# A change to a kernel

A Trainium2 kernel in raw Bass. Each change is traced through the code before it is run; then its result is given, and at the end why.

## The inputs

From the reference program:

~~~python
kernel_name = 'mk_gnn_preln_d1_gnn_r16_14283c'
_drawn_inputs = setup_inputs
def setup_inputs(seed: int=0):
    np.random.seed(seed)
    _w = jnp.asarray
    def _rec_inputs():
        import jax
        import jax.numpy as jnp
        _gk = jax.random.key(seed)
        x = -0.000202 + 1 * jax.random.normal(jax.random.fold_in(_gk, 1), (6250, 128), jnp.float32)
        src = jax.random.randint(jax.random.fold_in(_gk, 2), (200000,), 0, 6250, jnp.int32)
        dst = jnp.minimum((6250 * jax.random.uniform(jax.random.fold_in(_gk, 3), (200000,)) ** 2.0).astype(jnp.int32), 99999)
        _o = jnp.argsort(dst, stable=True)
        src = src[_o]
        dst = dst[_o]
        return (x, src, dst)
    x, src, dst = _rec_inputs()
    def _L0_gnn_setup():
        import jax, jax.numpy as jnp
        import numpy as np
        N = 3125
        E = 50000
        DIN = 128
        H = 256
        DOUT = 128
        NEG_SLOPE = 0.01
        def _lin(key, din, dout):
            return jax.random.normal(key, (din, dout), jnp.float32) * (1.0 / np.sqrt(din))
        def _sage_conv(x, src, dst, Wl, bl, Wr):
            agg = jax.ops.segment_max(x[src], dst, num_segments=x.shape[0])
            agg = jnp.where(jnp.isfinite(agg), agg, 0.0)
            return agg @ Wl + bl + x @ Wr
        key = jax.random.key(seed)
        ks = jax.random.split(key, 10)
        return {'x': jax.random.normal(ks[0], (N, DIN), jnp.float32), 'edge_index': jax.random.randint(ks[1], (2, E), 0, N, dtype=jnp.int64), 'Wl1': _lin(ks[2], DIN, H), 'bl1': jnp.zeros((H,), jnp.float32), 'Wr1': _lin(ks[3], DIN, H), 'Wl2': _lin(ks[4], H, H), 'bl2': jnp.zeros((H,), jnp.float32), 'Wr2': _lin(ks[5], H, H), 'Wl3': _lin(ks[6], H, DOUT), 'bl3': jnp.zeros((DOUT,), jnp.float32), 'Wr3': _lin(ks[7], H, DOUT)}
    _L0_gnn_all = _L0_gnn_setup()
    _L0_gnn_in = {k: v for k, v in _L0_gnn_all.items() if k in ('Wl1', 'bl1', 'Wr1', 'Wl2', 'bl2', 'Wr2', 'Wl3', 'bl3', 'Wr3')}
    del _L0_gnn_all
    return {'x': x, 'src': src, 'dst': dst, 'L0_gnn_Wl1': _L0_gnn_in['Wl1'], 'L0_gnn_bl1': _L0_gnn_in['bl1'], 'L0_gnn_Wr1': _L0_gnn_in['Wr1'], 'L0_gnn_Wl2': _L0_gnn_in['Wl2'], 'L0_gnn_bl2': _L0_gnn_in['bl2'], 'L0_gnn_Wr2': _L0_gnn_in['Wr2'], 'L0_gnn_Wl3': _L0_gnn_in['Wl3'], 'L0_gnn_bl3': _L0_gnn_in['bl3'], 'L0_gnn_Wr3': _L0_gnn_in['Wr3']}
def setup_inputs(seed=0):
    import zlib
    import numpy as np
    out = dict(_drawn_inputs(seed))
    spreads = {'L0_gnn_bl1': (0.0, 0.27), 'L0_gnn_bl2': (0.0, 0.1), 'L0_gnn_bl3': (0.0, 0.285)}
    factors = {}
    for name, (base, spread) in spreads.items():
        noise = np.random.default_rng([zlib.crc32(name.encode()), seed]).standard_normal(out[name].shape)
        drawn = base * np.exp(spread * noise) if base else spread * noise
        out[name] = jnp.asarray(drawn.astype(out[name].dtype))
    for name, factor in factors.items():
        out[name] = (out[name] * factor).astype(out[name].dtype)
    return out
~~~

## The kernel

This version passes the check below. Parts that the changes do not touch are left out, as marked.

~~~python
from contextlib import ExitStack
import concourse.bass as bass
from concourse import mybir
ALU = mybir.AluOpType
ACT = mybir.ActivationFunctionType
AXIS = mybir.AxisListType
F32 = mybir.dt.float32
BF16 = mybir.dt.bfloat16
# ... lines 9 to 21 stand in the diff
DMA = 16
LOWEST = -3.4028234663852886e38
TOP_EXPONENT = 0x7F000000
SLOPE = 0.01
EPS = 1e-5
NO_NODE = 1 << 20
TILE_MASK = 0x7FFFFF80
def gnn_program(nc, x, src, dst, weights, out):
# ... lines 30 to 52 stand in the diff
        return [b for b in range(BLOCKS) if width(b, last)]
    LANDED = [DMA * ((STEPS - 1) * BLOCK_COLS + width(b, True)) for b in range(BLOCKS)]
    LOGGED = [DMA * (STEPS - 1 + (width(b, True) > 0)) for b in range(BLOCKS)]
    tables = [nc.dram_tensor(f"features_{l}", (NODES, s[0]), F32).ap() for l, s in enumerate(shapes)]
    widths = sorted({s[0] for s in shapes})
    logs = {w: nc.dram_tensor(f"running_max_log_{w}", (LOG_ROWS, w), F32).ap() for w in widths}
    with ExitStack() as ctx:
        def sb(name, shape, dt=F32):
            return ctx.enter_context(nc.sbuf_tensor(name, shape, dt))
        def ps(name, shape, dt=F32):
            return ctx.enter_context(nc.psum_tensor(name, shape, dt))
        def sem(name):
            return ctx.enter_context(nc.semaphore(name))
        ring = sb("ring", [P, RING_COLS * F_MAX])
# ... lines 67 to 75 stand in the diff
        restart_all = edges[:, 1, :].bitcast(F32)
        restart = restart_all[:, 0:COLS]
# ... lines 78 to 89 stand in the diff
            wl_sb.append(sb(f"wl{l}", [P, k // P, n]))
# ... lines 91 to 93 left out
        lane = sb("lane", [P, 2 * P])
# ... lines 95 to 99 left out
        next_first = sb("next_first", [P, CHAINS], I32)
# ... lines 101 to 103 left out
        joins = sb("joins", [P, CHAINS])
# ... lines 105 to 114 stand in the diff
        std = sb("std", [P, TILES])
        rstd = sb("rstd", [P, TILES])
        shift = sb("shift", [P, TILES])
        eps = sb("eps", [P, 1])
# ... lines 119 to 130 stand in the diff
        finite = [sb(f"finite{b}", [P, 2 * F_MAX], I32) for b in range(3)]
        z_sum = [sb(f"z_sum{b}", [P, 2 * F_MAX]) for b in range(3)]
        h_out = [sb(f"h_out{k}", [P, 2 * F_MAX]) for k in range(STORES)]
# ... lines 134 to 144 stand in the diff
        stats_done, var_done, std_done, norm_ready = (
            sem("stats_done"), sem("var_done"), sem("std_done"), sem("norm_ready"))
        h0_scaled, h0_rest_done = sem("h0_scaled"), sem("h0_rest_done")
        h0_done, h0_stored, empty_stored = sem("h0_done"), sem("h0_stored"), sem("empty_stored")
# ... lines 149 to 158 stand in the diff
        in_loaded = [sem(f"in_loaded{b}") for b in range(2)]
        in_turned, in_copied, own_mm, own_done = (
            sem("in_turned"), sem("in_copied"), sem("own_mm"), sem("own_done"))
        carry_turned, join_step, incoming_ready, incoming_turned = (
            sem("carry_turned"), sem("join_step"), sem("incoming_ready"), sem("incoming_turned"))
        patch_landed, patched, patch_stored = sem("patch_landed"), sem("patched"), sem("patch_stored")
        ends_open = sem("ends_open")
# ... lines 166 to 173 stand in the diff
        BINS = NODES + 1
# ... lines 175 to 189 left out
        sort_placed, sort_v, sort_open = sem("sort_placed"), sem("sort_v"), sem("sort_open")
        assert 2 * COLS * DMA < 1 << 16
        sort_bins, sort_done = sem("sort_bins"), sem("sort_done")
# ... lines 193 to 201 stand in the diff
            w = shapes[l][0]
            body = logs[w][0:P * COLS, :].rearrange("(p c) f -> p (c f)", p=P)
# ... lines 204 to 214 left out
        def _(pool):
# ... lines 216 to 271 left out
            for l, (w, _n) in enumerate(shapes):
# ... lines 273 to 277 left out
                def gather(i, first, last):
                    for b in used_blocks(last):
# ... lines 280 to 282 left out
                        pool.sem_inc(gathers_open, 1)
                        for u in range(width(b, last)):
                            c = b * BLOCK_COLS + u
# ... lines 286 to 292 stand in the diff
                with pool.Fori(1 if l == 0 else 0, STEPS - 1) as i:
                    gather(i, False, False)
                gather(STEPS - 1, False, True)
                for b in range(BLOCKS):
                    pool.wait_ge(logged[b], LOGGED[b] * (l + 1))
                pool.wait_ge(prep_done, PREP)
                for h in range(CHAINS):
                    pool.indirect_dma_start(
# ... lines 301 to 313 stand in the diff
                for t in range(TILES):
                    pool.indirect_dma_start(
# ... lines 316 to 319 left out
        def _(dve):
# ... lines 321 to 335 left out
            dve.tensor_scalar(ident[:, :], lane[:, 0:P], part[:, 0:1], None, ALU.is_equal).then_inc(const_done, 1)
            dve.tensor_scalar(node[:, 0, :], lane[:, 0:TILES], float(P), part[:, 0:1],
                              ALU.mult, ALU.add).then_inc(const_done, 1)
# ... lines 339 to 344 stand in the diff
            def statistics(s):
# ... lines 346 to 419 left out
            with dve.If(dve.value_load(unsorted[0:1, 0:1], min_val=0, max_val=1 << 24)):
# ... lines 421 to 432 left out
                with dve.Fori(0, COLS) as g:
                    sort_group(g, True)
# ... lines 435 to 470 stand in the diff
            dve.scalar_tensor_tensor(out=passes[:, :], in0=lead[:, :], scalar=float(RUN),
# ... lines 472 to 486 stand in the diff
                dve.tensor_scalar(diag[:, 1, h, :], ident[:, :], passes[:, h:h + 1], None,
                                  ALU.mult).then_inc(join_diag, 1)
            dve.wait_ge(join_spread, 1)
            dve.tensor_scalar(join_row[:, :, :].rearrange("p a b -> p (a b)"), carry_ps[:, 0:2 * RUNS],
# ... lines 491 to 574 stand in the diff
                    dve.tensor_tensor_scan(carry_scan[:, c, :], join_row[:, 1, :],
                                           carry_ps[:, c * RUNS:(c + 1) * RUNS], 0.0,
                                           ALU.add, ALU.max).then_inc(join_step, 1)
                for c in range(kc):
                    before = sum(s[0] for s in shapes[:l]) // P
# ... lines 580 to 587 stand in the diff
                                  ALU.max).then_inc(patched, 1)
# ... lines 589 to 601 left out
                def add_own(q):
                    b = q % 3
                    dve.wait_ge(z_ready, PAIRS * l + q + 1)
                    dve.tensor_tensor(z_sum[b][:, 0:2 * n], mm_ps[b][:, 0:2 * n],
                                      own[:, q * 2 * n:(q + 1) * 2 * n], ALU.add).then_inc(sum_done, 1)
# ... lines 607 to 621 stand in the diff
                    dve.wait_ge(h_stored[q % STORES], PER_OUT * l + DMA * (q // STORES))
                    dve.tensor_tensor(h_out[q % STORES][:, 0:2 * n], mm_ps[b][:, 0:2 * n],
# ... lines 624 to 628 left out
                for q in range(PAIRS + 2):
# ... lines 630 to 637 left out
                    if q >= 2 and l == LAYERS - 1:
# ... lines 639 to 645 stand in the diff
            for f in range(2):
                for h in range(CHAINS):
                    mm = pe.matmul(carry_ps[:, (f * CHAINS + h) * P:(f * CHAINS + h + 1) * P], ones[:, :],
# ... lines 649 to 652 left out
            for l, (w, n) in enumerate(shapes):
# ... lines 654 to 667 left out
                def own_pair(j):
                    for p in range(2):
                        own_turn(j, p)
# ... lines 671 to 697 stand in the diff
                        f = (LAST - CHAINS + h) * w + c * P
                        turn = pe.transpose(carry_ps[:, (c * CHAINS + h) * P:(c * CHAINS + h + 1) * P],
# ... lines 700 to 738 left out
        def _(act):
# ... lines 740 to 745 left out
            for s in range(TAIL_STEPS):
# ... lines 747 to 749 left out
                for k in range(s * TAIL_TILES, s * TAIL_TILES + ACT_TILES):
# ... lines 751 to 757 stand in the diff
                if l == 0:
# ... lines 759 to 773 left out
                def keep_own(j, p):
                    act.wait_ge(own_mm, j * 2 + (TILES * l + p + 1))
                    act.wait_ge(weights_loaded, N_WEIGHTS)
                    nc.scalar.activation(own[:, bass.ds(j * (2 * n) + p * n, n)], mm_ps[p][:, 0:n],
                                         ACT.Copy).then_inc(own_done, 1)
# ... lines 779 to 802 stand in the diff
                    keep_pair(j, True)
                keep_pair(PAIRS - 1, False)
                for q in range(PAIRS):
# ... lines 806 to 814 stand in the diff
            h0_rows = tables[0].rearrange("(t p) f -> p t f", p=P)
# ... lines 816 to 826 left out
            for l, (wl, bl, wr) in enumerate(weights):
                sp.dma_start(wr_sb[l][:, :, :], wr.rearrange("(c p) n -> p c n", p=P)).then_inc(weights_loaded, DMA)
                sp.dma_start(wl_sb[l][:, :, :], wl.rearrange("(c p) n -> p c n", p=P)).then_inc(weights_loaded, DMA)
# ... lines 830 to 836 stand in the diff
                sp.wait_ge(h0_rest_done, s + 1)
                sp.dma_start(h0_rows[:, t, :], h0_all[:, t, :]).then_inc(h0_stored, DMA)
            for l, (w, n) in enumerate(shapes):
                def log_step(i, last):
                    for b in used_blocks(last):
                        c, columns = b * BLOCK_COLS, width(b, last)
                        sp.wait_ge(block_scanned, i * BLOCKS + (SIGNED * l + BLOCKS + b + 1))
                        sp.dma_start(log_block(l, i, b, columns), ring[:, c * w:(c + columns) * w]
                                     ).then_inc(logged[b], DMA)
# ... lines 846 to 851 stand in the diff
                    rows = made[q * 2 * P:(q + 1) * 2 * P, :]
                    sp.dma_start(rows.rearrange("(t p) f -> p t f", p=P),
# ... lines 854 to 857 left out
def kernel(**inputs):
# ... lines 859 to 863 left out
    edges = inputs["src"].shape[0]
    group = P * TAIL_TILES
# ... lines 866 to 883 left out
    given = {
        name: nc.dram_tensor(name, a.shape, mybir.dt.from_np(a.dtype), kind="ExternalInput").ap()
# ... lines 886 to 892 left out
~~~

## The check

Each version is built for the chip and then run in the instruction-level simulator with its race detector on. The run must end, and the outputs must be finite and agree with the reference within bounds. A version can fail by a data race, a semaphore race, a deadlock, NaN or inf, wrong values, a read of memory that it has not written, or a refusal by the build. The simulator fills memory that was never written with NaN and refuses most reads of bytes that still belong to an earlier tile.

## Change 1, to the kernel above

~~~diff
--- before.py
+++ after.py
@@ -9,13 +9,15 @@
 I32 = mybir.dt.int32
 U32 = mybir.dt.uint32
 P = 128
-BLOCKS = 6
-BLOCK_COLS = 9
+BLOCKS = 7
+BLOCK_COLS = 8
 RING_COLS = BLOCKS * BLOCK_COLS
-CHAINS = 1
+CHAINS = 4
 RUNS = CHAINS * P
-SIGNAL_AT = CHAINS + 1
 BANK = 512
+GROUPS = RING_COLS // CHAINS
+BLOCK_GROUPS = BLOCK_COLS // CHAINS
+TURNS = 2 * GROUPS + 1
 TAIL_TILES = 10
 STORES = 5
 ACT_TILES = 8
@@ -30,23 +32,22 @@
     NODES, F_IN = x.shape
     RUN = src.shape[1]
     COLS = CHAINS * RUN
-    CHUNKS = -(-RUN // (BANK - 2))
-    CHUNK = RUN // CHUNKS
-    SEL_BUFS = 4 // max(2, CHUNKS)
     TILES = NODES // P
     STEPS = -(-COLS // RING_COLS)
     LAST = COLS - (STEPS - 1) * RING_COLS
     TAIL_STEPS = TILES // TAIL_TILES
     PAIRS = TILES // 2
     assert TILES % TAIL_TILES == 0
-    assert PAIRS < STEPS and CHUNK * CHUNKS == RUN and COLS % 2 == 0 and CHUNKS <= 4
+    assert PAIRS < STEPS and RUN + 3 <= BANK and CHAINS % 2 == 0
     shapes = [wl.shape for wl, _, _ in weights]
     F_MAX = max(max(s) for s in shapes)
     KC_MAX = F_MAX // P
-    LOG_ROWS = P * COLS + 1
+    NO_EDGES = P * COLS
+    PATCHED = NO_EDGES + 1
+    LOG_ROWS = PATCHED + RUNS
     SIGNED = STEPS * BLOCKS + 1
-    assert TILES % 2 == 0 and PAIRS % STORES == 0 and (BLOCKS - 1) * BLOCK_COLS + SIGNAL_AT < LAST
-    assert LAST % CHAINS == 0 and KC_MAX * RUNS <= BANK
+    assert TILES % 2 == 0 and PAIRS % STORES == 0 and (BLOCKS - 1) * BLOCK_COLS < LAST
+    assert LAST % CHAINS == 0 and KC_MAX * RUNS <= 2 * BANK and CHAINS * F_MAX <= 2 * BANK
     def width(b, last):
         return max(0, min(BLOCK_COLS, LAST - b * BLOCK_COLS)) if last else BLOCK_COLS
     def used_blocks(last):
@@ -67,9 +68,7 @@
         second = RING_COLS * F_IN
         x_all = ring[:, 0:TILES * F_IN].rearrange("p (t f) -> p t f", f=F_IN)
         h0_all = ring[:, second:second + TILES * F_IN].rearrange("p (t f) -> p t f", f=F_IN)
-        PICK_WORDS = CHAINS * TILES * P // 2
-        assert second >= TILES * F_IN and second + max(TILES * F_IN, PICK_WORDS) <= RING_COLS * F_MAX
-        pick = ring[:, second:second + PICK_WORDS].bitcast(BF16).rearrange("p (h v) -> p h v", h=CHAINS)
+        assert second >= TILES * F_IN and second + TILES * F_IN <= RING_COLS * F_MAX
         own = sb("own", [P, TILES * F_MAX])
         edges = sb("edges", [P, 2, STEPS * RING_COLS], I32)
         src_t = edges[:, 0, :]
@@ -78,12 +77,15 @@
         src_turns = src_t[:, 0:COLS].rearrange("p (j h) -> p h j", h=CHAINS)
         restart_turns = restart.rearrange("p (j h) -> p h j", h=CHAINS)
         src_runs = own[:, 0:COLS].bitcast(I32)
-        dst_t = sb("dst_t", [P, COLS], I32)
-        dst_runs = dst_t[:, :].rearrange("p (h j) -> p h j", h=CHAINS)
-        dst_low = sb("dst_low", [P, CHAINS, RUN + 2], BF16)
-        dst_high = sb("dst_high", [P, CHAINS, RUN], BF16)
-        stage = sb("stage", [P, BLOCKS, 2, BLOCK_COLS], I32)
-        restart_now = stage[:, :, 1, :].bitcast(F32)
+        dst_t = own[:, 6 * BANK:6 * BANK + COLS].bitcast(I32)
+        picks = own[:, :].bitcast(BF16)
+        PICK = CHAINS * 2 * P
+        assert COLS <= 4 * BANK and PICK == 2 * 2 * F_MAX
+        dst_runs = dst_t.rearrange("p (h j) -> p h j", h=CHAINS)
+        dst_low = sb("dst_low", [P, CHAINS, RUN + 3], BF16)
+        dst_high = sb("dst_high", [P, CHAINS, RUN + 3], BF16)
+        not_below = sb("not_below", [P, CHAINS, 2 * P], BF16)
+        stage = sb("stage", [P, BLOCKS, BLOCK_COLS], I32)
         end_row = sb("end_row", [P, TILES], I32)
         wl_sb, wr_sb, b_sb = [], [], []
         for l, (k, n) in enumerate(shapes):
@@ -105,10 +107,10 @@
         passes = sb("passes", [P, CHAINS])
         lead_row = sb("lead_row", [P, CHAINS])
         patch_row = sb("patch_row", [P, CHAINS], I32)
-        bounds = sb("bounds", [P, CHAINS, 2])
-        pick_bounds = sb("pick_bounds", [P, PAIRS, 2 * CHAINS])
+        bounds = sb("bounds", [P, 2, CHAINS])
+        pick_bounds = sb("pick_bounds", [P, 2, PAIRS * CHAINS])
         node = sb("node", [P, 3, TILES])
-        diag = sb("diag", [P, 2, CHAINS, P])
+        diag = own[:, 4 * BANK:6 * BANK].rearrange("p (a h m) -> p a h m", a=2, h=CHAINS)
         join_row = sb("join_row", [P, 2, RUNS])
         stats = sb("stats", [P, TAIL_TILES, 6])
         mean_var = sb("mean_var", [P, TILES, 2])
@@ -119,12 +121,14 @@
         unsorted = sb("unsorted", [P, 1], I32)
         upto = sb("upto", [P, TILES])
         below = sb("below", [P, TILES])
-        run_id = sb("run_id", [P, TILES, 2])
+        run_id = sb("run_id", [P, TILES, 3])
         signs = [sb(f"signs{k}", [P, RUN], BF16) for k in range(2)]
         zeros = sb("zeros", [P, 2 * F_MAX])
         empty_row = sb("empty_row", [1, F_MAX])
         own_edges = sb("own_edges", [P, TILES])
-        ends = sb("ends", [P, TILES])
+        in_run = sb("in_run", [P, TILES])
+        in_patch = sb("in_patch", [P, TILES])
+        leads_run = sb("leads_run", [P, TILES])
         h_in = [sb(f"h_in{b}", [P, F_MAX]) for b in range(2)]
         h_turned = [sb(f"h_turned{b}", [P, KC_MAX, P]) for b in range(2)]
         agg = [sb(f"agg{b}", [P, 2 * F_MAX]) for b in range(3)]
@@ -134,11 +138,14 @@
         carry_scan = sb("carry_scan", [P, KC_MAX, RUNS])
         incoming = sb("incoming", [P, KC_MAX, RUNS])
         patch = sb("patch", [P, CHAINS * F_MAX])
-        spare_ps = ps("spare_ps", [P, 4, BANK])
-        turn_ps = [ps("turn_ps0", [P, BANK]), ps("turn_ps1", [P, BANK]), spare_ps[:, 0, :]]
-        mm_ps = [ps("mm_ps0", [P, BANK]), ps("mm_ps1", [P, BANK]), spare_ps[:, 1, :]]
-        carry_ps, back_ps = spare_ps[:, 2, :], spare_ps[:, 3, :]
-        sel_ps = [spare_ps[:, k * (4 // SEL_BUFS):k * (4 // SEL_BUFS) + CHUNKS, :] for k in range(SEL_BUFS)]
+        banks = ps("banks", [P, 8, BANK])
+        turn_ps = [banks[:, 0, :], banks[:, 6, :], banks[:, 7, :]]
+        mm_ps = [banks[:, 1, :], banks[:, 2, :], banks[:, 3, :]]
+        sum_ps = banks[:, 3:5, :].rearrange("p b f -> p (b f)")
+        restart_ps = banks[:, 5, 0:RING_COLS]
+        sel_ps = [banks[:, 6, :], banks[:, 7, :]]
+        carry_ps = banks[:, 3:5, :].rearrange("p b f -> p (b f)")
+        back_ps = banks[:, 6:8, :].rearrange("p b f -> p (b f)")
         x_loaded = [sem(f"x_loaded{s}") for s in range(TAIL_STEPS)]
         edges_loaded, weights_loaded = sem("edges_loaded"), sem("weights_loaded")
         iota_done, const_done, prep_done = sem("iota_done"), sem("const_done"), sem("prep_done")
@@ -149,10 +156,10 @@
         join_diag, join_spread = sem("join_diag"), sem("join_spread")
         gathers_open = sem("gathers_open")
         landed = [sem(f"landed{b}") for b in range(BLOCKS)]
-        column_scanned = sem("column_scanned")
+        turn = sem("turn")
         block_scanned, restart_staged = sem("block_scanned"), sem("restart_staged")
         logged = [sem(f"logged{b}") for b in range(BLOCKS)]
-        pick_lower, pick_ready = sem("pick_lower"), sem("pick_ready")
+        pick_lower, pick_upper, pick_ready = sem("pick_lower"), sem("pick_upper"), sem("pick_ready")
         selected, upto_counted, below_counted = sem("selected"), sem("upto_counted"), sem("below_counted")
         run_kept = sem("run_kept")
         ends_step = sem("ends_step")
@@ -166,8 +173,8 @@
         end_landed = [sem(f"end_landed{t}") for t in range(TILES)]
         agg_turned, mask_done, guard_open, agg_done = (
             sem("agg_turned"), sem("mask_done"), sem("guard_open"), sem("agg_done"))
-        z_ready, sum_done, scaled, leaked, h_done = (
-            sem("z_ready"), sem("sum_done"), sem("scaled"), sem("leaked"), sem("h_done"))
+        z_ready, sum_done, leaked, h_done = (
+            sem("z_ready"), sem("sum_done"), sem("leaked"), sem("h_done"))
         agg_zeroed = sem("agg_zeroed")
         h_stored = [sem(f"h_stored{k}") for k in range(STORES)]
         residual_loaded = sem("residual_loaded")
@@ -193,9 +200,9 @@
         sort_w, sort_x = sem("sort_w"), sem("sort_x")
         LAYERS = len(shapes)
         LOADS = 2 + 2 * CHAINS
-        CONSTS = 14 + 2 * CHAINS
-        PREP = 17 + 2 * CHAINS
-        ENDS = 6
+        CONSTS = 15 + 2 * CHAINS
+        PREP = 20 + 2 * CHAINS
+        ENDS = 11
         N_WEIGHTS = 3 * LAYERS * DMA
         PER_OUT = PAIRS // STORES * DMA
         def log_block(l, step, b, columns):
@@ -286,7 +293,7 @@
                             pool.indirect_dma_start(
                                 ring[:, c * w:(c + 1) * w], None, tables[l],
                                 bass.IndirectOffsetOnAxis(
-                                    ap=stage[:, b, 0, u:u + 1].bitcast(U32), axis=0),
+                                    ap=stage[:, b, u:u + 1].bitcast(U32), axis=0),
                             ).then_inc(landed[b], DMA)
                 if l == 0:
                     gather(0, True, False)
@@ -301,13 +308,7 @@
                         patch[:, h * w:(h + 1) * w], None, logs[w],
                         bass.IndirectOffsetOnAxis(ap=patch_row[:, h:h + 1].bitcast(U32), axis=0),
                     ).then_inc(patch_landed, DMA)
-                pool.wait_ge(patched, l + 1)
-                for h in range(CHAINS):
-                    pool.indirect_dma_start(
-                        logs[w], bass.IndirectOffsetOnAxis(ap=patch_row[:, h:h + 1].bitcast(U32), axis=0),
-                        patch[:, h * w:(h + 1) * w], None,
-                    ).then_inc(patch_stored, DMA)
-                pool.wait_ge(patch_stored, DMA * CHAINS * (l + 1))
+                pool.wait_ge(patch_stored, DMA * (l + 1))
                 pool.wait_ge(empty_stored, DMA * len(widths))
                 pool.wait_ge(ends_step, ENDS)
                 pool.sem_inc(ends_open, 1)
@@ -339,6 +340,7 @@
             for h in range(CHAINS):
                 dve.tensor_copy(dst_low[:, h, RUN:RUN + 1], part[:, 0:1]).then_inc(const_done, 1)
                 dve.memset(dst_low[:, h, RUN + 1:RUN + 2], float(h)).then_inc(const_done, 1)
+            dve.memset(dst_high[:, :, RUN:RUN + 2], 0.0).then_inc(const_done, 1)
             dve.wait_ge(const_done, 12)
             dve.tensor_scalar(node[:, 1, :], node[:, 0, :], 0.5, None, ALU.add).then_inc(const_done, 1)
             dve.tensor_scalar(node[:, 2, :], node[:, 0, :], -0.5, None, ALU.add).then_inc(const_done, 1)
@@ -435,36 +437,38 @@
                 dve.wait_ge(sort_done, DMA * (3 + LOADS))
             dve.tensor_copy(src_turns, src_runs.rearrange("p (h j) -> p h j", h=CHAINS)).then_inc(prep_done, 1)
             dve.wait_ge(prep_done, 1)
-            dve.tensor_copy(stage[:, 0:BLOCKS - 1, 0, :],
+            dve.tensor_copy(stage[:, 0:BLOCKS - 1, :],
                             src_t[:, 0:(BLOCKS - 1) * BLOCK_COLS].rearrange("p (b u) -> p b u", u=BLOCK_COLS)
                             ).then_inc(block_scanned, BLOCKS - 1)
             scratch = restart[:, :].bitcast(I32)
             scratch_ints = scratch.rearrange("p (h j) -> p h j", h=CHAINS)
-            dve.tensor_scalar(scratch, dst_t[:, :], P - 1, None, ALU.bitwise_and).then_inc(prep_done, 1)
+            dve.tensor_scalar(scratch, dst_t, P - 1, None, ALU.bitwise_and).then_inc(prep_done, 1)
             dve.tensor_copy(run_start[:, :], dst_runs[:, :, 0]).then_inc(prep_done, 1)
-            dve.tensor_copy(bounds[:, :, 0], dst_runs[:, :, 0]).then_inc(prep_done, 1)
-            dve.tensor_copy(bounds[:, :, 1], next_first[:, :]).then_inc(prep_done, 1)
+            dve.tensor_copy(bounds[:, 0, :], dst_runs[:, :, 0]).then_inc(prep_done, 1)
+            dve.tensor_copy(bounds[:, 1, :], next_first[:, :]).then_inc(prep_done, 1)
             dve.wait_ge(prep_done, 5)
             dve.tensor_copy(dst_low[:, :, 0:RUN], scratch_ints).then_inc(prep_done, 1)
-            dve.memset(bounds[0:1, 0:1, 0], -1.0).then_inc(prep_done, 1)
+            dve.tensor_copy(dst_low[:, :, RUN + 2], scratch_ints[:, :, 0]).then_inc(prep_done, 1)
+            dve.memset(bounds[0:1, 0, 0:1], -1.0).then_inc(prep_done, 1)
             dve.tensor_tensor(joins[:, :], dst_runs[:, :, 0], prev_last[:, :], ALU.is_equal).then_inc(prep_done, 1)
-            dve.wait_ge(prep_done, 8)
-            dve.tensor_scalar(scratch, dst_t[:, :], TILE_MASK, None, ALU.bitwise_and).then_inc(prep_done, 1)
-            dve.scalar_tensor_tensor(
-                out=pick_bounds[:, :, :],
-                in0=lane[:, 0:PAIRS].unsqueeze(2).to_broadcast([P, PAIRS, 2 * CHAINS]), scalar=-2.0 * P,
-                in1=bounds[:, :, :].rearrange("p h e -> p (h e)").unsqueeze(1)
-                .to_broadcast([P, PAIRS, 2 * CHAINS]),
-                op0=ALU.mult, op1=ALU.add).then_inc(prep_done, 1)
-            dve.wait_ge(prep_done, 10)
-            dve.tensor_copy(dst_high[:, :, :], scratch_ints).then_inc(prep_done, 1)
-            dve.wait_ge(prep_done, 11)
+            dve.wait_ge(prep_done, 9)
+            dve.tensor_scalar(scratch, dst_t, TILE_MASK, None, ALU.bitwise_and).then_inc(prep_done, 1)
+            for e in range(2):
+                dve.scalar_tensor_tensor(
+                    out=pick_bounds[:, e, :].rearrange("p (i h) -> p i h", h=CHAINS),
+                    in0=lane[:, 0:PAIRS].unsqueeze(2).to_broadcast([P, PAIRS, CHAINS]), scalar=-2.0 * P,
+                    in1=bounds[:, e, :].unsqueeze(1).to_broadcast([P, PAIRS, CHAINS]),
+                    op0=ALU.mult, op1=ALU.add).then_inc(prep_done, 1)
+            dve.wait_ge(prep_done, 12)
+            dve.tensor_copy(dst_high[:, :, 0:RUN], scratch_ints).then_inc(prep_done, 1)
+            dve.tensor_copy(dst_high[:, :, RUN + 2], scratch_ints[:, :, 0]).then_inc(prep_done, 1)
+            dve.wait_ge(prep_done, 14)
             for h in range(CHAINS):
                 dve.tensor_scalar(scratch_runs[:, h, :], dst_runs[:, h, :], run_start[:, h:h + 1], None,
                                   ALU.is_equal).then_inc(prep_done, 1)
-            dve.wait_ge(prep_done, 11 + CHAINS)
+            dve.wait_ge(prep_done, 14 + CHAINS)
             dve.tensor_reduce(lead[:, :], scratch_runs, AXIS.X, ALU.add).then_inc(prep_done, 1)
-            dve.wait_ge(prep_done, 12 + CHAINS)
+            dve.wait_ge(prep_done, 15 + CHAINS)
             for h in range(CHAINS):
                 dve.tensor_scalar(lead_row[:, h:h + 1], lead[:, h:h + 1], float(CHAINS), float(h - CHAINS),
                                   ALU.mult, ALU.add).then_inc(prep_done, 1)
@@ -472,15 +476,13 @@
                                      in1=joins[:, :], op0=ALU.is_equal, op1=ALU.mult).then_inc(prep_done, 1)
             dve.tensor_tensor(restart_turns[:, :, 1:RUN], dst_runs[:, :, 1:RUN], dst_runs[:, :, 0:RUN - 1],
                               ALU.not_equal).then_inc(prep_done, 1)
-            dve.wait_ge(prep_done, 14 + 2 * CHAINS)
+            dve.wait_ge(prep_done, 17 + 2 * CHAINS)
             dve.tensor_scalar(patch_row[:, :], lead_row[:, :], part[:, 1:2], None, ALU.add).then_inc(prep_done, 1)
             dve.tensor_scalar(restart_turns[:, :, 1:RUN], restart_turns[:, :, 1:RUN], LOWEST, None,
                               ALU.mult).then_inc(prep_done, 1)
             dve.memset(restart_turns[:, :, 0], LOWEST).then_inc(prep_done, 1)
             dve.wait_ge(prep_done, PREP)
-            dve.tensor_copy(restart_now[:, 0:BLOCKS - 1, :],
-                            restart[:, 0:(BLOCKS - 1) * BLOCK_COLS].rearrange("p (b u) -> p b u", u=BLOCK_COLS)
-                            ).then_inc(restart_staged, 1)
+            dve.tensor_copy(restart_ps, restart[:, 0:RING_COLS]).then_inc(restart_staged, 1)
             for h in range(CHAINS):
                 dve.tensor_scalar(diag[:, 0, h, :], ident[:, :], joins[:, h:h + 1], None,
                                   ALU.mult).then_inc(join_diag, 1)
@@ -491,84 +493,113 @@
                               -LOWEST, LOWEST, ALU.mult, ALU.add).then_inc(join_diag, 1)
             for l, (w, n) in enumerate(shapes):
                 kc = w // P
-                def slot(c):
-                    return ring[:, c * w:(c + 1) * w]
-                def pick_from(i, h):
-                    dve.tensor_scalar(pick[:, h, bass.ds(i * (2 * P), 2 * P)], lane[:, :],
-                                      pick_bounds[:, bass.ds(i, 1), 2 * h:2 * h + 1].rearrange("p a b -> p (a b)"),
-                                      None, ALU.is_ge).then_inc(pick_lower, 1)
-                def pick_below(i, h):
-                    dve.wait_ge(pick_lower, i * CHAINS + (h + 1))
-                    at = bass.ds(i * (2 * P), 2 * P)
-                    dve.scalar_tensor_tensor(
-                        out=pick[:, h, at], in0=lane[:, :],
-                        scalar=pick_bounds[:, bass.ds(i, 1), 2 * h + 1:2 * h + 2].rearrange("p a b -> p (a b)"),
-                        in1=pick[:, h, at], op0=ALU.is_lt, op1=ALU.mult).then_inc(pick_ready, 1)
+                def group(g):
+                    at = g % GROUPS * CHAINS * w
+                    return ring[:, at:at + CHAINS * w]
+                across = [P, CHAINS, 2 * P]
+                def pick_slot(i):
+                    return picks[:, bass.ds(i * PICK, PICK)].rearrange("p (h v) -> p h v", h=CHAINS)
+                def pick_from(i):
+                    dve.tensor_tensor(pick_slot(i), lane[:, :].unsqueeze(1).to_broadcast(across),
+                                      pick_bounds[:, 0, bass.ds(i * CHAINS, CHAINS)].unsqueeze(2).to_broadcast(across),
+                                      ALU.is_ge).then_inc(pick_lower, 1)
+                def pick_not_below(i):
+                    dve.wait_ge(pick_ready, i + 1)
+                    dve.tensor_tensor(not_below[:, :, :], lane[:, :].unsqueeze(1).to_broadcast(across),
+                                      pick_bounds[:, 1, bass.ds(i * CHAINS, CHAINS)].unsqueeze(2).to_broadcast(across),
+                                      ALU.is_ge).then_inc(pick_upper, 1)
+                def pick_below(i):
+                    dve.wait_ge(pick_lower, i + 1)
+                    dve.wait_ge(pick_upper, i + 1)
+                    dve.tensor_tensor(pick_slot(i), pick_slot(i), not_below[:, :, :],
+                                      ALU.subtract).then_inc(pick_ready, 1)
                 def stage_block(i, b, ahead):
-                    dve.tensor_copy(stage[:, b, :, :],
-                                    edges[:, :, bass.ds((i + ahead) * RING_COLS + b * BLOCK_COLS, BLOCK_COLS)]
+                    dve.tensor_copy(stage[:, b, :],
+                                    src_t[:, bass.ds((i + ahead) * RING_COLS + b * BLOCK_COLS, BLOCK_COLS)]
                                     ).then_inc(block_scanned, 1)
-                def scan_step(i, last, picks):
-                    for b in range(BLOCKS):
-                        dve.wait_ge(landed[b], i * (DMA * BLOCK_COLS) + (LANDED[b] * l + DMA * width(b, last)))
-                        for u in range(width(b, last)):
-                            c = b * BLOCK_COLS + u
-                            carried = RING_COLS if c <= SIGNAL_AT else 0
-                            dve.wait_ge(column_scanned, carried + c + 1 - CHAINS)
-                            dve.scalar_tensor_tensor(
-                                out=slot(c), in0=slot((c - CHAINS) % RING_COLS),
-                                scalar=restart_now[:, b, u:u + 1],
-                                in1=slot(c), op0=ALU.add, op1=ALU.max).then_inc(column_scanned, 1)
-                            if u == SIGNAL_AT:
-                                dve.wait_ge(column_scanned, carried + c - 1)
-                                if b == 0:
-                                    dve.sem_inc(column_scanned, -RING_COLS)
-                                    stage_block(i, BLOCKS - 1, 0)
-                                elif last:
-                                    stage_block(0, b - 1, 0)
-                                else:
-                                    stage_block(i, b - 1, 1)
-                        if picks and b in (1, 2):
-                            for h in range(CHAINS):
-                                if b == 1:
-                                    pick_from(i, h)
-                                else:
-                                    pick_below(i, h)
+                def scan_step(i, last, picking):
+                    groups = LAST // CHAINS if last else GROUPS
+                    for g in range(groups):
+                        b, k = divmod(g, BLOCK_GROUPS)
+                        carried = TURNS if g == 0 else 0
+                        dve.wait_ge(turn, carried + 2 * g)
+                        dve.tensor_tensor(
+                            sum_ps[:, 0:CHAINS * w].rearrange("p (h f) -> p h f", h=CHAINS),
+                            group(g - 1).rearrange("p (h f) -> p h f", h=CHAINS),
+                            restart_ps[:, g * CHAINS:(g + 1) * CHAINS].unsqueeze(2).to_broadcast([P, CHAINS, w]),
+                            ALU.add).then_inc(turn, 1)
+                        if g == groups - 1:
+                            dve.wait_ge(turn, 2 * g + 1)
+                            nxt = 0 if last else (i + 1) * RING_COLS
+                            dve.tensor_copy(restart_ps, restart_all[:, bass.ds(nxt, RING_COLS)]).then_inc(turn, 1)
+                        columns = CHAINS * (k + 1) if last else width(b, last)
+                        if last or k == 0:
+                            dve.wait_ge(landed[b], i * (DMA * BLOCK_COLS) + (LANDED[b] * l + DMA * columns))
+                        dve.wait_ge(turn, carried + 2 * g + 1)
+                        dve.tensor_tensor(group(g), sum_ps[:, 0:CHAINS * w], group(g), ALU.max).then_inc(turn, 1)
+                        if k == 0:
+                            dve.wait_ge(turn, carried + 2 * g + 1)
+                            if b == 0:
+                                dve.sem_inc(turn, -TURNS)
+                                stage_block(i, BLOCKS - 1, 0)
+                            elif last:
+                                stage_block(0, b - 1, 0)
+                            else:
+                                stage_block(i, b - 1, 1)
+                        elif picking and b == 1:
+                            pick_from(i)
+                        elif picking and b == 2:
+                            pick_not_below(i)
+                        elif picking and b == 3:
+                            pick_below(i)
                     if last:
-                        dve.wait_ge(column_scanned, LAST)
-                        dve.sem_inc(column_scanned, -LAST)
+                        dve.wait_ge(turn, 2 * groups + 1)
+                        dve.sem_inc(turn, -(2 * groups + 1))
                         dve.sem_inc(block_scanned, 1)
+                def end_rows():
+                    dve.wait_ge(below_counted, TILES + 2)
+                    dve.wait_ge(run_kept, TILES)
+                    of_run, of_chain, first = run_id[:, :, 0], run_id[:, :, 1], run_id[:, :, 2]
+                    dve.tensor_tensor(own_edges[:, :], upto[:, :], below[:, :], ALU.subtract).then_inc(ends_step, 1)
+                    dve.scalar_tensor_tensor(out=in_run[:, :], in0=of_run, scalar=float(COLS), in1=of_chain,
+                                             op0=ALU.mult, op1=ALU.add).then_inc(ends_step, 1)
+                    dve.scalar_tensor_tensor(out=in_patch[:, :], in0=of_run, scalar=float(CHAINS), in1=of_chain,
+                                             op0=ALU.mult, op1=ALU.add).then_inc(ends_step, 1)
+                    dve.tensor_tensor(leads_run[:, :], first, node[:, 0, :], ALU.is_equal).then_inc(ends_step, 1)
+                    dve.wait_ge(ends_step, 4)
+                    dve.scalar_tensor_tensor(out=in_run[:, :], in0=upto[:, :], scalar=CHAINS / 2, in1=in_run[:, :],
+                                             op0=ALU.mult, op1=ALU.add).then_inc(ends_step, 1)
+                    dve.wait_ge(ends_step, 5)
+                    dve.tensor_scalar(in_run[:, :], in_run[:, :], float(COLS // 2 - CHAINS - NO_EDGES), None,
+                                      ALU.add).then_inc(ends_step, 1)
+                    dve.wait_ge(ends_step, 6)
+                    dve.scalar_tensor_tensor(out=in_patch[:, :], in0=in_patch[:, :], scalar=float(PATCHED - NO_EDGES),
+                                             in1=in_run[:, :], op0=ALU.add, op1=ALU.subtract).then_inc(ends_step, 1)
+                    dve.wait_ge(ends_step, 7)
+                    dve.tensor_tensor(in_patch[:, :], in_patch[:, :], leads_run[:, :], ALU.mult).then_inc(ends_step, 1)
+                    dve.wait_ge(ends_step, 8)
+                    dve.tensor_tensor(in_run[:, :], in_run[:, :], in_patch[:, :], ALU.add).then_inc(ends_step, 1)
+                    dve.wait_ge(ends_step, 9)
+                    dve.scalar_tensor_tensor(out=in_run[:, :], in0=own_edges[:, :], scalar=0.0,
+                                             in1=in_run[:, :], op0=ALU.is_gt, op1=ALU.mult).then_inc(ends_step, 1)
+                    dve.wait_ge(ends_step, 10)
+                    dve.tensor_scalar(end_row[:, 0:TILES], in_run[:, :], float(NO_EDGES), None,
+                                      ALU.add).then_inc(ends_step, 1)
                 dve.wait_ge(const_done, CONSTS)
                 if l == 0:
                     dve.wait_ge(restart_staged, 1)
                     dve.wait_ge(h0_stored, DMA * TAIL_STEPS)
-                dve.memset(ring[:, (RING_COLS - CHAINS) * w:RING_COLS * w], 0.0).then_inc(column_scanned, RING_COLS)
+                dve.memset(group(GROUPS - 1), 0.0).then_inc(turn, TURNS)
                 if l == 0:
                     with dve.Fori(0, PAIRS) as i:
                         scan_step(i, False, True)
                     with dve.Fori(PAIRS, STEPS - 1) as i:
                         scan_step(i, False, False)
+                    end_rows()
                 else:
                     with dve.Fori(0, STEPS - 1) as i:
                         scan_step(i, False, False)
                 scan_step(STEPS - 1, True, False)
-                def end_rows():
-                    dve.wait_ge(below_counted, TILES + SEL_BUFS)
-                    dve.tensor_tensor(own_edges[:, :], upto[:, :], below[:, :], ALU.subtract).then_inc(ends_step, 1)
-                    dve.scalar_tensor_tensor(out=ends[:, :], in0=run_id[:, :, 0], scalar=float(COLS),
-                                             in1=run_id[:, :, 1], op0=ALU.mult, op1=ALU.add).then_inc(ends_step, 1)
-                    dve.wait_ge(ends_step, 2)
-                    dve.scalar_tensor_tensor(out=ends[:, :], in0=upto[:, :], scalar=CHAINS / 2, in1=ends[:, :],
-                                             op0=ALU.mult, op1=ALU.add).then_inc(ends_step, 1)
-                    dve.wait_ge(ends_step, 3)
-                    dve.tensor_scalar(ends[:, :], ends[:, :], float(COLS // 2 - CHAINS - P * COLS), None,
-                                      ALU.add).then_inc(ends_step, 1)
-                    dve.wait_ge(ends_step, 4)
-                    dve.scalar_tensor_tensor(out=ends[:, :], in0=own_edges[:, :], scalar=0.0,
-                                             in1=ends[:, :], op0=ALU.is_gt, op1=ALU.mult).then_inc(ends_step, 1)
-                    dve.wait_ge(ends_step, 5)
-                    dve.tensor_scalar(end_row[:, 0:TILES], ends[:, :], float(P * COLS), None,
-                                      ALU.add).then_inc(ends_step, 1)
                 dve.wait_ge(carry_turned, l + 1)
                 dve.wait_ge(join_diag, 2 * CHAINS + 1)
                 for c in range(kc):
@@ -580,8 +611,6 @@
                     dve.wait_ge(join_step, before + c + 1)
                     dve.tensor_tensor(incoming[:, c, 1:RUNS], carry_scan[:, c, 0:RUNS - 1],
                                       join_row[:, 0, 1:RUNS], ALU.add).then_inc(incoming_ready, 1)
-                if l == 0:
-                    end_rows()
                 dve.wait_ge(incoming_turned, l + 1)
                 dve.wait_ge(patch_landed, DMA * CHAINS * (l + 1))
                 dve.tensor_tensor(patch[:, 0:CHAINS * w], patch[:, 0:CHAINS * w], back_ps[:, 0:CHAINS * w],
@@ -607,15 +636,17 @@
                 def leaky(q):
                     b = q % 3
                     kept = PER_OUT * l + DMA * (q // STORES)
-                    dve.wait_ge(scaled, PAIRS * l + q + 1)
+                    dve.wait_ge(sum_done, PAIRS * l + q + 1)
                     if l < LAYERS - 1:
                         if kept:
                             dve.wait_ge(h_stored[q % STORES], kept)
-                        dve.tensor_tensor(h_out[q % STORES][:, 0:2 * n], z_sum[b][:, 0:2 * n],
-                                          mm_ps[b][:, 0:2 * n], ALU.max).then_inc(h_done, 1)
+                        dve.scalar_tensor_tensor(out=h_out[q % STORES][:, 0:2 * n], in0=z_sum[b][:, 0:2 * n],
+                                                 scalar=SLOPE, in1=z_sum[b][:, 0:2 * n],
+                                                 op0=ALU.mult, op1=ALU.max).then_inc(h_done, 1)
                     else:
-                        dve.tensor_tensor(mm_ps[b][:, 0:2 * n], z_sum[b][:, 0:2 * n],
-                                          mm_ps[b][:, 0:2 * n], ALU.max).then_inc(leaked, 1)
+                        dve.scalar_tensor_tensor(out=mm_ps[b][:, 0:2 * n], in0=z_sum[b][:, 0:2 * n],
+                                                 scalar=SLOPE, in1=z_sum[b][:, 0:2 * n],
+                                                 op0=ALU.mult, op1=ALU.max).then_inc(leaked, 1)
                 def residual(q):
                     b = q % 3
                     dve.wait_ge(leaked, q + 1)
@@ -639,7 +670,7 @@
                         residual(q - 2)
         @block.tensor
         def _(pe):
-            pe.sem_inc(below_counted, SEL_BUFS)
+            pe.sem_inc(below_counted, 2)
             pe.wait_ge(order_checked, 3)
             pe.matmul(back_ps[:, 0:1], ones[:, :], disorder[:, :], start=True, stop=True).then_inc(order_summed, 1)
             pe.wait_ge(join_diag, 2 * CHAINS)
@@ -671,27 +702,20 @@
                         own_project(j, p)
                 def select_run(i, p):
                     pe.wait_ge(below_counted, i * 2 + (p + 1))
-                    sel = sel_ps[p % SEL_BUFS]
-                    for c in range(CHUNKS):
-                        for h in range(CHAINS):
-                            chosen = pick[:, h, bass.ds(i * (2 * P) + p * P, P)]
-                            more = 2 if c == CHUNKS - 1 else 0
-                            pe.matmul(sel[:, c, 0:CHUNK + more], chosen,
-                                      dst_low[:, h, c * CHUNK:(c + 1) * CHUNK + more],
-                                      start=(h == 0), stop=False, skip_group_check=True)
-                            mm = pe.matmul(sel[:, c, 0:CHUNK], chosen, dst_high[:, h, c * CHUNK:(c + 1) * CHUNK],
-                                           start=False, stop=(h == CHAINS - 1), skip_group_check=True)
+                    for h in range(CHAINS):
+                        chosen = picks[:, bass.ds(i * PICK + (h * 2 + p) * P, P)]
+                        pe.matmul(sel_ps[p][:, 0:RUN + 3], chosen, dst_low[:, h, :], start=(h == 0), stop=False)
+                        mm = pe.matmul(sel_ps[p][:, 0:RUN + 3], chosen, dst_high[:, h, :],
+                                       start=False, stop=(h == CHAINS - 1))
                     mm.then_inc(selected, 1)
-                def select_pair(i):
-                    pe.wait_ge(pick_ready, i * CHAINS + CHAINS)
-                    for p in range(2):
-                        select_run(i, p)
                 with pe.Fori(0, PAIRS) as i:
+                    if l == 0:
+                        pe.wait_ge(pick_ready, i + 2)
+                        for p in range(2):
+                            select_run(i, p)
                     own_pair(i)
-                    if l == 0:
-                        select_pair(i)
                 if l == 0:
-                    pe.wait_ge(below_counted, TILES + SEL_BUFS)
+                    pe.wait_ge(below_counted, TILES + 2)
                 pe.wait_ge(block_scanned, SIGNED * (l + 1) + BLOCKS - 1)
                 for c in range(kc):
                     for h in range(CHAINS):
@@ -751,7 +775,7 @@
                     nc.scalar.activation(h0_all[:, k, :], x_all[:, k, :], ACT.Relu, bias=shift[:, k:k + 1],
                                          scale=rstd[:, k:k + 1]).then_inc(h0_done, 1)
             act.sem_inc(upto_counted, 1)
-            act.wait_ge(prep_done, PREP)
+            act.wait_ge(join_diag, 2 * CHAINS + 1)
             for b in range(3):
                 nc.scalar.activation(agg[b][:, :], zeros[:, :], ACT.Copy).then_inc(agg_zeroed, 1)
             for l, (w, n) in enumerate(shapes):
@@ -779,24 +803,22 @@
                 def count_run(j, p):
                     act.wait_ge(selected, j * 2 + (p + 1))
                     act.wait_ge(upto_counted, j * 2 + (p + 1))
-                    sel = sel_ps[p % SEL_BUFS]
-                    signs_of = [signs[k][:, :].rearrange("p (c j) -> p c j", c=CHUNKS) for k in range(2)]
-                    nc.scalar.activation(signs_of[0], sel[:, :, 0:CHUNK], ACT.Sign,
+                    nc.scalar.activation(signs[0][:, :], sel_ps[p][:, 0:RUN], ACT.Sign,
                                          bias=node[:, 1, bass.ds(j * 2 + p, 1)], scale=-1.0,
                                          accum_out=upto[:, bass.ds(j * 2 + p, 1)]).then_inc(upto_counted, 1)
                     nc.scalar.activation(run_id[:, bass.ds(j * 2 + p, 1), :].rearrange("p a b -> p (a b)"),
-                                         sel[:, CHUNKS - 1, CHUNK:CHUNK + 2], ACT.Copy).then_inc(run_kept, 1)
-                    act.wait_ge(below_counted, j * 2 + (p + SEL_BUFS))
-                    nc.scalar.activation(signs_of[1], sel[:, :, 0:CHUNK], ACT.Sign,
+                                         sel_ps[p][:, RUN:RUN + 3], ACT.Copy).then_inc(run_kept, 1)
+                    act.wait_ge(below_counted, j * 2 + (p + 2))
+                    nc.scalar.activation(signs[1][:, :], sel_ps[p][:, 0:RUN], ACT.Sign,
                                          bias=node[:, 2, bass.ds(j * 2 + p, 1)], scale=-1.0,
                                          accum_out=below[:, bass.ds(j * 2 + p, 1)]).then_inc(below_counted, 1)
                 def keep_pair(j, more):
+                    if l == 0:
+                        for p in range(2):
+                            count_run(j, p)
                     for p in range(2):
                         keep_turned(j, p, more)
                         keep_own(j, p)
-                    if l == 0:
-                        for p in range(2):
-                            count_run(j, p)
                 load(0, 0)
                 load(1, 1)
                 with act.Fori(0, PAIRS - 1) as j:
@@ -806,9 +828,6 @@
                     b = q % 3
                     act.wait_ge(z_ready, PAIRS * l + q + 1)
                     nc.scalar.activation(agg[b][:, :], zeros[:, :], ACT.Copy).then_inc(agg_zeroed, 1)
-                    act.wait_ge(sum_done, PAIRS * l + q + 1)
-                    nc.scalar.activation(mm_ps[b][:, 0:2 * n], z_sum[b][:, 0:2 * n], ACT.Copy,
-                                         scale=SLOPE).then_inc(scaled, 1)
         @block.sync
         def _(sp):
             x_rows = x.rearrange("(t p) f -> p t f", p=P)
@@ -830,7 +849,7 @@
                 sp.dma_start(b_sb[l][:, :], bl.rearrange("(a n) -> a n", a=1)).then_inc(weights_loaded, DMA)
             sp.wait_ge(const_done, CONSTS)
             for w in widths:
-                sp.dma_start(logs[w][P * COLS:LOG_ROWS, :], empty_row[:, 0:w]).then_inc(empty_stored, DMA)
+                sp.dma_start(logs[w][NO_EDGES:PATCHED, :], empty_row[:, 0:w]).then_inc(empty_stored, DMA)
             for s in range(TAIL_STEPS):
                 t = slice(s * TAIL_TILES, (s + 1) * TAIL_TILES)
                 sp.wait_ge(h0_done, ACT_TILES * (s + 1))
@@ -846,6 +865,9 @@
                 with sp.Fori(0, STEPS - 1) as i:
                     log_step(i, False)
                 log_step(STEPS - 1, True)
+                sp.wait_ge(patched, l + 1)
+                sp.dma_start(logs[w][PATCHED:LOG_ROWS, :].rearrange("(p h) f -> p (h f)", p=P),
+                             patch[:, 0:CHAINS * w]).then_inc(patch_stored, DMA)
                 made = tables[l + 1] if l < LAYERS - 1 else out
                 for q in range(PAIRS):
                     sp.wait_ge(h_done, PAIRS * l + q + 1)
~~~

### Trace

1. Hunks in order.
- Constants: ring becomes 7 blocks × 8 columns, `CHAINS` 4, `GROUPS` 14, `BLOCK_GROUPS` 2, `TURNS` 29.
- Sizes: `CHUNKS` and `SEL_BUFS` go; `NO_EDGES`, `PATCHED` and `LOG_ROWS` come.
- SBUF: `dst_t`, `diag` and `picks` become views of `own`; `not_below` is new; `stage` loses its restart half; `dst_low` and `dst_high` gain three columns; `bounds` is re-laid; `in_run`, `in_patch` and `leads_run` replace `ends`.
- PSUM: one `banks` tensor. `turn_ps` = 0, 6, 7; `mm_ps` = 1, 2, 3; `sum_ps` and `carry_ps` = 3-4; `restart_ps` = 5; `sel_ps` = 6, 7; `back_ps` = 6-7.
- Semaphores: `turn` replaces `column_scanned`, `pick_upper` is added, `scaled` removed; `CONSTS`, `PREP` and `ENDS` move.
- Pool: stage index; patch store moves to the sync queue.
- Vector: prep, picks in three parts, grouped scan, earlier `end_rows`, fused leaky.
- Tensor and Scalar: selection goes before the own projection, counting before the own copies; the `scaled` activation goes.
- Sync: empty row at `NO_EDGES`; patch rows stored by one DMA.

2. Shapes. 200000 edges over 512 runs need a `RUN` of at least 391. Taking 391 (the padding lines are left out), `COLS` is 1564, `STEPS` 28, `LAST` 52. Taking the nodes padded to 6400, `TILES` is 50 and `PAIRS` 25. Then 25 < 28, 394 ≤ 512, 48 < 52, 52 % 4 = 0, and both 1024-word bounds hold. The asserts pass.

3. Prep counts. `src_turns` gives 1; mask, `run_start` and two bounds give 5; `dst_low` twice, memset and `joins` give 9; mask and two pick bounds give 12; `dst_high` twice gives 14; then 14+4, lead 19, four `lead_row` 23, the passes and restart compares 25 = 17+8. Three more reach 28 = `PREP`. `ENDS`: four, then seven singles, is 11. Beside its `2 * CHAINS`, `CONSTS` grows by the one new memset. These agree.

4. `turn`, first trip. The memset of `group(13)` adds 29. At g=0 the add waits for 29 and gives 30; the max waits for 30 and gives 31; `dve.sem_inc(turn, -TURNS)` leaves 2 once the max ends. At g=1 the wait is for 2. At g=13 the add gives 27, the restart copy 28, the max 29, which the next trip's g=0 needs. In the last step there are 13 groups: at g=12 the add gives 25, the copy 26, the max 27, equal to `2 * groups + 1`. The chain closes.

5. Do ring and stage slots free up in time? At k=0 the wait `carried + 2 * g + 1` means that the add reading `group(g - 1)` has finished, so block b-1 is fully read. Its gathers were waited for at its own k=0. `block_scanned` starts at 6, reaches 7 at b=0 and 8 at b=1; the log of block 0 waits for 0+7+0+1 = 8. Consistent.

6. Picks, first trip. With `picking` true the k=1 groups call the helpers. g=3 (b=1) calls `pick_from(0)`, giving `pick_lower` 1. g=5 (b=2) calls `pick_not_below(0)`, whose first line is `dve.wait_ge(pick_ready, i + 1)`, that is, `pick_ready >= 1`. g=7 (b=3) calls `pick_below(0)`, which ends with `.then_inc(pick_ready, 1)`. Who raises `pick_ready` before g=5?

7. The printed lines after the change increment it only in `pick_below`. The seeds printed are `pe.sem_inc(below_counted, 2)`, `act.sem_inc(upto_counted, 1)` and the `turn` memset; none is for `pick_ready`. Could an untouched, omitted line seed it? Before the change PE waited for `i * CHAINS + CHAINS`, which with one chain is i+1, and run i's pick was increment number i+1. A seed of 1 would have let PE read pick i before it was written, and that version passes. An unchanged seed is therefore excluded, and a new one would be in the diff.

8. Consequence. In step 0 at g=5 the Vector queue waits for `pick_ready` 1 while it holds 0. The only producer is two groups later in the same queue. That queue cannot pass the wait. PE waits in its first trip for `pick_ready, i + 2` = 2, also unreachable; ACT waits for `selected` 1. Even reached, trips would be one short throughout: after `pick_below(i)` the count is i+1 against PE's i+2. The two offsets agree with each other and both presume a seed of 1 that no line supplies.

9. Remaining places: bank 6 is `sel_ps[0]` and `turn_ps[1]`. Can a PE transpose into `turn_ps[1]` hit it while ACT counts? `own_project(j, p)` shares the loop with `own_turn(j, p)`, so projection 0 comes before turn 1 and every later transpose. It consumes ACT's `h_turned` copy, which follows both `count_run` calls on ACT, a strict FIFO by the Trainium skill's PSUM page. The exact wait is in an omitted line; the visible order supports it.

10. `picks` slot i covers floats 512i to 512i+511, the same as own pair i at n=256. PE selects from it before projecting pair i, and ACT's `keep_own` follows `own_mm`, which is after those matmuls. `diag` (slots 4-5) has been read once `join_spread` is waited for, and the last read of `dst_t`, on the Vector queue, is covered by its wait for `prep_done` at `PREP`. No clash.

11. The last step waits for `DMA * CHAINS * (k + 1)` on `landed[b]`: at k=0, 64 of a possible 128, with eight gathers sharing the semaphore. The Trainium skill's DMA page warns that a later DMA's early engine completions can fill such a count. This is a real hazard, a wait that different increments can meet, but it lies in step 27, far after g=5 of step 0.

12. Operands: the grouped add takes `restart_ps` from PSUM and the ring from SBUF, and the max takes `sum_ps` and the ring: one PSUM tensor input each. The 394-column selection fits one bank. The patch rows `p * CHAINS + h` match `in_patch`. These are legal.

13. Ranking. The `pick_ready` cycle is met in the first scan step on every schedule. The partial `landed` wait would be a semaphore race later, but is not reached. The forecast is a deadlock.

Verdict before the run: it deadlocks (chance of passing: 4 in 100).

### Result

The version deadlocked.

~~~text
DeadlockException: Deadlock detected!
simulate(): machine quiescent with 5 timeline(s) still parked — deadlock:
  Core 0: DVE waits for an instruction of its own.
  The program has branches, so an instruction said to be still to come may never run.
  Core 0: DVE is stuck at I-6333 (FusedRegOps, just before kernel.py:508): pick_ready (Sem141) is 0 and must be >= 1. DVE I-2561 (TensorTensor, kernel.py:514) would add 1, but comes 10 instructions after this wait, on the same engine.
  Core 0: PL is stuck at I-418 (EventSemaphore, just before kernel.py:293): block_scanned (Sem130) is 9 and must be >= 10. DVE I-2472 (TensorCopy, kernel.py:517) adds 1 on each pass of its loop, and DVE is stuck in that loop at I-6333; 51 more instructions would add to it.
  Core 0: ACT is stuck at I-5397 (EventSemaphore, just before kernel.py:806): selected (Sem142) is 0 and must be >= 1. PE I-4299 (Matmult, kernel.py:708) would add 1, but comes 12 instructions after I-6367, where PE is stuck; 1 more instruction would add to it.
  Core 0: SP is stuck at I-6405 (FusedRegOps, just before kernel.py:863): block_scanned (Sem130) is 9 and must be >= 10. DVE I-2472 (TensorCopy, kernel.py:517) adds 1 on each pass of its loop, and DVE is stuck in that loop at I-6333; 51 more instructions would add to it.
  Core 0: PE is stuck at I-6367 (FusedRegOps, just before kernel.py:707): pick_ready (Sem141) is 0 and must be >= 2. DVE I-2561 (TensorTensor, kernel.py:514) would add 1, but comes 10 instructions after I-6333, where DVE is stuck.
~~~

## Trying a fix

Steps 6 to 8 found it: DVE at I-6333 needs `pick_ready` 1, supplied only by I-2561 behind it; PE needs 2. Both offsets presume a seed of 1, so DVE supplies one. Step 11's partial `landed` wait, hidden behind it, gets the whole block's count.

~~~diff
--- before.py
+++ after.py
@@ -533,7 +533,6 @@
                             nxt = 0 if last else (i + 1) * RING_COLS
                             dve.tensor_copy(restart_ps, restart_all[:, bass.ds(nxt, RING_COLS)]).then_inc(turn, 1)
-                        columns = CHAINS * (k + 1) if last else width(b, last)
-                        if last or k == 0:
-                            dve.wait_ge(landed[b], i * (DMA * BLOCK_COLS) + (LANDED[b] * l + DMA * columns))
+                        if k == 0:
+                            dve.wait_ge(landed[b], i * (DMA * BLOCK_COLS) + (LANDED[b] * l + DMA * width(b, last)))
                         dve.wait_ge(turn, carried + 2 * g + 1)
                         dve.tensor_tensor(group(g), sum_ps[:, 0:CHAINS * w], group(g), ALU.max).then_inc(turn, 1)
@@ -588,4 +587,5 @@
                 dve.wait_ge(const_done, CONSTS)
                 if l == 0:
+                    dve.sem_inc(pick_ready, 1)
                     dve.wait_ge(restart_staged, 1)
                     dve.wait_ge(h0_stored, DMA * TAIL_STEPS)
~~~

The seed makes `pick_not_below(i)` wait for the previous `pick_below` and PE for its own pick. Later increments follow those waits in DVE order. In the last step each block is waited for whole, and Pool opens all its gathers together, so no new cycle appears. The risk is a second fault beyond the first scan step, in the shared banks, the views of `own` or the left-out lines; the printed orders there look sound. Chance of passing: 80 in 100.

The patched version failed with a semaphore race.

~~~text
SemaphoreRace: SP (I-5927) waits for semaphore $130 block_scanned >= 202, which can be met by DVE (I-2862) (incremented it to 202) and also by DVE (I-2865) (incremented it to 203): on hardware the wait may pass after either.
~~~

### A second try, on top of the first

The deadlock is gone; a fault that it hid now shows. SP's wait for 202 is block 5's log in step 27: 27*7 + 7 + 5 + 1. `block_scanned` starts at 6, so the 196th stage copy, `stage_block(0, 5, 0)` at g=12, makes 202, and `dve.sem_inc(block_scanned, 1)` makes 203. With `LAST` 52, g=12 is the last group, so that copy now follows the last max. The wait for `turn` 27 proves only the max done; the sequencer's increment may overtake the copy's. Scanning in groups of four, with the copy after its group's max, put the copy behind every scan instruction of the last step. The repair must order the last increment after the copy: a wait for `SIGNED * (l + 1) + BLOCKS - 2`, 202 in layer 0, right before it, which leaves all counts as SP and PE expect.

~~~diff
--- before.py
+++ after.py
@@ -555,4 +555,5 @@
                         dve.wait_ge(turn, 2 * groups + 1)
                         dve.sem_inc(turn, -(2 * groups + 1))
+                        dve.wait_ge(block_scanned, SIGNED * (l + 1) + BLOCKS - 2)
                         dve.sem_inc(block_scanned, 1)
                 def end_rows():
~~~

The wait counts all 196 copies of the layer plus the 6 carried in and the earlier layers' 197 each, so it is met by DVE's own earlier work and cannot deadlock. The increment to 203 then comes after the copy's to 202, and either SP wait has one meaning. The risk left is a further fault after the first layer's scan, in the joins, the shared banks or the values; none is visible in the printed lines. Chance of passing: 80 in 100.

The patched version passed the check.

The pass confirms that the seed and the ordering wait together cure both reported faults; the patched version was not run on a chip. `LAST` 52 rests on step 2's assumed padding. The `landed` hunk was never tested alone, so its need is unproven, and it gives up the last step's scan of a block's first group before its second lands. Placing the staging copy before its group's max would also let the final `turn` wait cover it, by the order of the queue.

By the printed lines, the race costs no value at the wait that the message names. The bare increment comes after the wait for `turn` 27, so block 5 is fully scanned whichever increment makes 202. For that wait the added line gives the count one meaning and satisfies the check. Pool's waits for `block_scanned` stand in left-out lines.

The first try's "Later increments follow those waits in DVE order" holds only for the Vector queue's own wait. DVE does not wait there for PE, so for PE's wait a later `pick_below` is ordered after the increments that the wait counts, which is enough.

## Why change 1 failed

Two rules decide the case.

On one in-order queue, a wait cannot come before the only increment that can meet it. The code and the first message show it. The VectorE queue is strict FIFO, so a chip would hang too (not run). Before the change `pick_below` waited only for `pick_lower`, raised earlier on its own queue.

A bare `sem_inc` is a sequencer's instruction and does not wait for earlier engine work to finish. The Trainium skill's PSUM page says that the sequencer waits for dispatch, not completion. An increment that a count leaves out, but that could meet it in place of one that it counts, must be ordered after the wait or after the increments that it counts. Before the change, with the sizes of step 2 and a single chain of 1564 columns, scan instructions followed the last staging copy, and the wait for `column_scanned` at `LAST` covered them before the bare increment.

The trace in hindsight. Steps 6 to 8 decided the first fault, and the message confirms their values.

Step 5 calls the counts "Consistent" after following only the first blocks of `block_scanned`. It did not follow the end of the last step, where the bare increment could overtake the last staging copy. That was the second fault.

Step 5 is also too wide in one place: "Its gathers were waited for at its own k=0". In the last step that wait asked for only 64 of 128 in a full block, the rest at k = 1, as step 11 itself found.

Step 11's hazard was not reached before the first try removed it. The patched version has one wait at k = 0 that asks for `DMA * width(b, last)`, so no run reports on the partial wait itself.

Step 7's doubt about an unseen seed is settled, since `pick_ready` stood at 0. Step 2 assumed `RUN` 391 and 50 tiles from left-out padding; the race's counts fit its 28 steps. Step 9 rested on an omitted wait, which no run tests by itself.

Step 1 has two slips in its list, neither of which bears on the faults. `dst_high` gains three columns, but `dst_low` gains only one, since it goes from `RUN + 2` to `RUN + 3`. `LOG_ROWS` does not come new either: it was `P * COLS + 1` and is redefined as `PATCHED + RUNS`.

To carry over. When a change adds a free-buffer wait whose producer is a later instruction on the same queue, compute the first trip from zero and find the line that supplies the starting credit. Check every other waiter whose offset includes that credit. When it moves an engine instruction that raises a semaphore, check each later bare increment of that semaphore that could meet a count in place of the instruction's own: it must still come after the instruction's own increment, or after every wait that counts the one and leaves out the other.
